# A change to a kernel

A Trainium2 kernel in raw Bass. Each change is traced through the code before it is run; then its result is given, and at the end why.

## The inputs

The reference program's inputs, by name, type and shape:

~~~text
x: float32 [1250, 768]
src: int32 [41250]
dst: int32 [41250]
L0_gnn_Wsrc: float32 [2, 768, 768]
L0_gnn_bsrc: float32 [2, 768]
L0_gnn_Wdst: float32 [2, 768, 768]
L0_gnn_bdst: float32 [2, 768]
L0_gnn_attn: float32 [2, 8, 96]
L0_gnn_ln_w: float32 [2, 768]
L0_gnn_ln_b: float32 [2, 768]
L0_gnn_on_w: float32 [768]
L0_gnn_on_b: float32 [768]
L0_mix_W_qkv: float32 [768, 2304]
L0_mix_b_qkv: float32 [2304]
L0_mix_W_out: float32 [768, 768]
L0_mix_b_out: float32 [768]
L0_ffn_in_weight: float32 [384, 768]
L0_ffn_in_bias: float32 [384]
L0_ffn_out_weight: float32 [384, 768]
~~~

## The kernel

This version passes the check below. Parts that the changes do not touch are left out, as marked.

~~~python
from contextlib import ExitStack, contextmanager
import concourse.bass as bass
from concourse import mybir
F32, BF16, I32 = mybir.dt.float32, mybir.dt.bfloat16, mybir.dt.int32
ALU, ACT, AX = mybir.AluOpType, mybir.ActivationFunctionType, mybir.AxisListType
P = 128
N, D, E = 1250, 768, 41250
LAYERS, H = 2, 8
HD = D // H
NT = -(-N // P)
FULL = N // P
LAST = N - FULL * P
KC = D // P
HALF = D // 2
HK = P // H
HW = HD + 1
QUAD = 4
# ... lines 18 to 24 left out
UNROLL = 4
S = 32
QS = P // S
# ... lines 28 to 34 left out
SPLIT = 3
SP_ROWS = SPLIT * S
THIRD, THIRD_BITS = 171, 9
BANK = 512
# ... lines 39 to 51 left out
    def __init__(self, engine, sem, at=0):
        self.engine, self.sem, self.at = engine, sem, at
    def __call__(self, instruction):
        self.at = self.at + 1
# ... lines 56 to 58 left out
    def sb(name, shape, dtype=F32):
        return ctx.enter_context(nc.sbuf_tensor(name, shape, dtype))
# ... lines 61 to 75 left out
def rows_of(ap, t):
    return ap[:, bass.ds(t, 1), :].rearrange("p o d -> p (o d)")
# ... lines 78 to 82 left out
    def __init__(self, sb, name, sems, count=NT):
        self.count = count
        self.stats = sb(name + "_stats", [P, 2 * count, 6])
        self.mean = sb(name + "_mean", [P, count])
        self.dev = sb(name + "_dev", [P, count, 4])
        self.var = sb(name + "_var", [P, count])
        self.rstd = sb(name + "_rstd", [P, count])
        self.work = sb(name + "_work", [P, count])
        self.stats_done, self.order, self.applied = sems
# ... lines 92 to 116 left out
        for _ in range(ROOT_STEPS):
# ... lines 118 to 240 left out
        at = j * NM
# ... lines 242 to 253 left out
        ident=sb("ident", [P, P]),
        iota_p=sb("iota_p", [P, 1]),
        node_of=sb("node_of", [P, 1]),
        split_of=sb("split_of", [P, 1]),
# ... lines 258 to 263 left out
        src_index=sb("src_index", [P, NM + UNROLL, G], I32),
# ... lines 265 to 278 left out
        table=dram("table", [NT * P, TX]),
# ... lines 280 to 282 left out
def by_head(ap):
    return ap.rearrange("p (g h r) -> p h g r", h=H, r=QUAD)
# ... lines 285 to 294 left out
def places_of(nc, engine, places, m, macros, count=NS):
# ... lines 296 to 305 left out
    def __init__(self, nc, sb):
        self.room = sb("ah_room", [P, 2 * G * TX])
        self.w_src, self.w_loaded = self.room[:, 0:KC * D].rearrange("p (c n) -> p c n", c=KC), nc.alloc_semaphore("ah_w_loaded")
        self.rows = [self.room[:, b * G * TX:(b + 1) * G * TX].rearrange("p (j x) -> p j x", j=G) for b in range(2)]
        self.place = [sb(f"ah_place{b}", [SP_ROWS, ME], BF16) for b in range(2)]
        self.index = [sb(f"ah_index{b}", [P, G], I32) for b in range(UNROLL)]
        self.attn_rows, self.attn_size, self.attn_sign = sb("ah_attn_rows", [KC, P]), sb("ah_attn_size", [P, KC]), sb("ah_attn_sign", [P, KC])
        self.cont_b, self.ends = sb("ah_cont_b", [P, 1], BF16), sb("ah_ends", [P, 2])
        self.pair_sign, self.sign_mask = sb("ah_pair_sign", [P, KC]), sb("ah_sign_mask", [P, KC, H])
# ... lines 315 to 317 left out
        def sb(name, shape, dtype=F32):
            return ctx.enter_context(nc.sbuf_tensor(f"{name}_{layer}", shape, dtype))
# ... lines 320 to 322 left out
        index, attn_size, pair_sign, sign_mask = ahead.index, ahead.attn_size, ahead.pair_sign, ahead.sign_mask
        place = [*ahead.place, *(sb(f"at_place{b}", [SP_ROWS, ME], BF16) for b in range(2, UNROLL))]
        relu = [sb(f"at_relu{c}", [P, ME]) for c in range(KC)]
        flags = [sb(f"at_flags{b}", [P, 2, P], BF16) for b in range(UNROLL)]
        left = [sb(f"at_left{b}", [P, P]) for b in range(2)]
        right, shifted = sb("at_right", [P, P]), sb("at_shifted", [P, P])
# ... lines 329 to 334 left out
        reached, known, apart = sb("at_reached", [P, 1]), sb("at_known", [P, 1]), sb("at_apart", [P, 1])
# ... lines 336 to 338 left out
        turned = [psum(f"at_turned{c}") for c in range(BANKS)]
# ... lines 340 to 344 left out
        local_loaded, flags_loaded, gathered = (
            sems[len(AT_SIGNALS) + k * UNROLL:len(AT_SIGNALS) + (k + 1) * UNROLL] for k in range(3))
# ... lines 347 to 581 left out
                def copy_index(m, b):
                    dve.tensor_copy(index[b][:], rows_of(src_index, m)).then_inc(index_ready, 1)
# ... lines 584 to 659 left out
CUTS = [(at, min(CUT, NT * P - at)) for at in range(0, NT * P, CUT)]
assert CUT <= BANK
class TileLists:
    def __init__(self, keep, sb):
        self.start, self.first = sb("mx_start", [P, NS + 1]), sb("ix_first", [P, NS + 1])
        self.size, self.size_i, self.none = sb("ix_size", [P, NS]), sb("ix_size_i", [P, NS], I32), sb("ix_none", [P, NS])
        self.tile_no, self.step_to = sb("ix_tile_no", [P, COLS]), sb("ix_step", [P, NS - 1])
        self.passed, self.share = sb("ix_passed", [P, COLS, NS - 1]), sb("ix_share", [P, COLS, NS - 1])
        self.split_i, self.quarter = sb("ix_split_i", [P, 1], I32), sb("ix_quarter", [P, COLS], I32)
        self.blk, self.blk_i, self.shift = sb("ix_blk", [P, COLS]), sb("ix_blk_i", [P, COLS], I32), sb("ix_shift", [P, COLS])
        self.base, self.base_i = sb("ix_base", [P, COLS]), sb("ix_base_i", [P, COLS], I32)
        self.base_made, self.lists_made = keep(["ix_base_made", "ix_lists_made"])
# ... lines 672 to 683 left out
        start, first, size, size_i, none, tile_no, step_to = self.start, self.first, self.size, self.size_i, self.none, self.tile_no, self.step_to
# ... lines 685 to 711 left out
def load_and_mix(keep, lists, first_ps, turn_bias, query_products, query_exp, take_query, bias_turned, x, src, dst, W_qkv, b_qkv, nodes_t, kv, wq, q_bias, wq_loaded, q_bias_loaded, nc, nodes, ident, iota_p, node_of, split_of, iota_row,
                 row_valid, head_mask, head_rows, quarter_mask, src_pad, dst_pad, unsorted, **_):
    with ExitStack() as ctx:
        sb = allocator(nc, ctx)
# ... lines 716 to 722 left out
        here, after, falls = sb("mx_here", [EP, ER]), sb("mx_after", [EP, ER]), sb("mx_falls", [EP, ER])
# ... lines 724 to 726 left out
        turned = first_ps[:].rearrange("p b n -> p (b n)")
        key_ps = ctx.enter_context(nc.psum_tensor("mx_key_ps", [P, 2, BANK], F32))
        value_ps = ctx.enter_context(nc.psum_tensor("mx_value_ps", [P, 2, BANK], F32))
        kv_ps = ctx.enter_context(nc.psum_tensor("mx_kv_ps", [P, 2, BANK], F32))
# ... lines 731 to 738 left out
        w_loaded = [keep([f"mx_w_loaded{s}{half}" for half in range(2)]) for s in range(2)]
# ... lines 740 to 827 left out
                def product(t, s, ps, taken, done):
                    if t:
                        pe.wait_ge(taken, t)
                    for half in range(2):
                        if t == 0:
                            pe.wait_ge(w_loaded[s][half], 16)
                        for c in range(KC):
                            last = pe.matmul(ps[:, half, 0:HALF], nodes_t[:, c, t * P:(t + 1) * P], w[s][:, c, half * HALF:(half + 1) * HALF],
                                             start=c == 0, stop=c == KC - 1)
                    last.then_inc(done, 1)
# ... lines 838 to 966 left out
ROWS = 4
def mix_queries_out_and_index(keep, lists, first_ps, room, query, query_products, query_exp, take_query, q_done, q_ready, ahead, Wsrc, W_qkv, kv, wq, wq_loaded, out_loads, x, dst, w_out, out_bias, offset, out_loaded, mixed_t, x_mix, late_mixed, nc, ident, iota_p, node_of, split_of, iota_row, src_index,
                      dst_local, first_dst, still_first, block_of, sum_of, src_pad, dst_pad, local_rows, global_rows, run_flags, block_list, **_):
    with ExitStack() as ctx:
        sb = allocator(nc, ctx)
# ... lines 972 to 974 left out
        before = sb("ix_before", [1, 1])
# ... lines 976 to 985 left out
        row, same, near, diff = (sb("ix_" + s, [1, NM, G]) for s in ("row", "same", "near", "diff"))
        spare = sb("ix_spare", [1, G])
        runs = sb("ix_runs", [P, COLS, 2, P], BF16)
        banks = ctx.enter_context(nc.psum_tensor("mx_banks", [P, 6, BANK], F32))
        num_ps, den_ps = ([banks[:, 2 * k + b, :] for b in range(2)] for k in range(2))
        out_ps, ps = [banks[:, 4:6, :], first_ps[:]], banks[:, 0:3, :]
        zeroed, pair_ready, weighed, out_taken, q_order = keep(["mx2_" + s for s in (
            "zeroed", "pair_ready", "weighed", "out_taken", "order")])
        CH = len(CUTS)
        STEPS = PAIRS * CH
# ... lines 996 to 1000 left out
        gathered = nc.alloc_semaphore("ix_gathered")
# ... lines 1002 to 1221 left out
def turned_nodes(sums):
    return sums[:].rearrange("p s d -> p (s d)")[:, 0:NT * D].rearrange("p (c n) -> p c n", c=KC)
def mix(keep, ahead, sums, Wsrc, x, src, dst, W_qkv, b_qkv, W_out, b_out, on_b, k):
    nc = k["nc"]
    with ExitStack() as ctx:
        sb = allocator(nc, ctx)
# ... lines 1228 to 1230 left out
        first_ps = ctx.enter_context(nc.psum_tensor("mx_first_ps", [P, 2, BANK], F32))
# ... lines 1232 to 1236 left out
        def query_products(pe, k):
# ... lines 1238 to 1240 left out
            for c in range(KC):
                last = pe.matmul(first_ps[:, k % 2, 0:size], wq[f % 2][:, c, :], nodes_t[:, c, at:at + size], start=c == 0, stop=c == KC - 1)
# ... lines 1243 to 1247 left out
        def query_exp(act, k):
            f, size = k // len(CUTS), CUTS[k % len(CUTS)][1]
# ... lines 1250 to 1255 left out
        def take_query(dve, k):
            f, size = k // len(CUTS), CUTS[k % len(CUTS)][1]
# ... lines 1258 to 1264 left out
        w_out, out_bias, offset = sb("mx_wo", [P, KC, D]), sb("mx_bo", [P, D]), sb("mx_offset", [P, D])
# ... lines 1266 to 1271 left out
class RowNorms:
    def __init__(self, nc, sb, name, parts, kinds):
        self.exponent, self.order, self.rooted = sb(name + "_exponent", [P, kinds * max(n for _, n in parts)]), nc.alloc_semaphore(name + "_order"), nc.alloc_semaphore(name + "_rooted")
        self.parts, self.kinds, self.width = parts, kinds, max(n for _, n in parts)
        self.total, self.centre = (sb(f"{name}_{s}", [P, kinds * NT]) for s in ("total", "centre"))
        shape = [P, len(parts) + kinds - 1, kinds * self.width]
        self.spread, self.rstd = sb(name + "_spread", shape), sb(name + "_rstd", shape)
        self.var = sb(name + "_var", shape[0:1] + shape[2:])
    def column(self, ap, t, kind):
        return ap[:, kind * NT + t:kind * NT + t + 1]
    def place(self, ap, t, kind):
        for g, (first, n) in enumerate(self.parts):
# ... lines 1284 to 1287 left out
        return next(g for g, (first, n) in enumerate(self.parts) if first <= t < first + n)
# ... lines 1289 to 1296 left out
    def ready(self, engine, t, kind=0):
        engine.wait_ge(self.rooted, self.part_of(t) * self.kinds + kind + 1)
    def scales(self, step, part, kind=0):
# ... lines 1300 to 1305 left out
class Settle:
    def __init__(self, nc, sb, psum, name, layer, sums, nodes, ident, ln_w, ln_b, norms, spare_ps=None, spared=0):
        self.spare_ps, self.spared = spare_ps, spared
        self.norms, self.parts = norms, norms.parts
        self.layer, self.sums, self.nodes, self.ident, self.ln_w, self.ln_b = layer, sums, nodes, ident, ln_w, ln_b
        self.gain, self.offset = sb(name + "_gain", [P, D]), sb(name + "_offset", [P, D])
        self.mean = [sb(f"{name}_mean{b}", [P, D]) for b in range(2)]
        self.bent = [sb(f"{name}_bent{b}", [P, D]) for b in range(2)]
        self.junk = sb(name + "_junk", [P, D])
        self.inverse = sb(name + "_inverse", [P, H])
        self.moved_ps = psum
        (self.loaded, self.moved, self.order, self.averaged, self.below, self.exp_done, self.lifted, self.settled, self.centred, self.squared,
         self.shrunk, self.finished) = (nc.alloc_semaphore(f"{name}_{s}") for s in (
             "loaded", "moved", "order", "averaged", "below", "exp_done", "lifted", "settled", "centred", "squared", "shrunk", "finished"))
    def target(self, t):
        return self.spare_ps if self.spare_ps is not None and t < self.spared and t % 2 else self.moved_ps
    def load(self, sp):
        sp.dma_start(self.gain[:], self.ln_w[self.layer:self.layer + 1, :].broadcast_to([P, D])).then_inc(self.loaded, 16)
        sp.dma_start(self.offset[:], self.ln_b[self.layer:self.layer + 1, :].broadcast_to([P, D])).then_inc(self.loaded, 16)
    def move(self, pe, t):
        if t >= (2 if self.spare_ps is not None and t < self.spared else 1):
            pe.wait_ge(self.averaged, t - 1 if self.spare_ps is not None and t < self.spared else t)
        for k in range(HH):
            for m in range(HM):
                for q in range(QS):
                    last = pe.matmul(self.target(t)[q * S:(q + 1) * S, k, m * HW:(m + 1) * HW], self.ident[:, m * S:(m + 1) * S],
                                     self.sums[:, q * NT + t, k * HW:(k + 1) * HW], start=True, stop=True)
        last.then_inc(self.moved, 1)
# ... lines 1334 to 1365 left out
    def square(self, act, t):
# ... lines 1367 to 1369 left out
        act.activation(self.junk[:], self.nodes[:, t, :], ACT.Square, bias=self.norms.centre_of(t), accum_out=self.norms.spread_of(t)).then_inc(self.squared, 1)
# ... lines 1371 to 1373 left out
    def close(self, dve, t, total=None):
        dve.wait_ge(self.shrunk, t + 1)
        self.norms.ready(dve, t)
        dve.scalar_tensor_tensor(self.nodes[:, t, :], self.nodes[:, t, :], self.norms.rstd_of(t), self.offset[:], ALU.mult, ALU.add,
                                 accum_out=total).then_inc(self.finished, 1)
TURN_PARTS = ((0, 1), (1, 2), (3, 2), (5, 2), (7, 2), (9, 1))
# ... lines 1380 to 1385 stand in the diff
    return ap.rearrange("p (g x) -> p g x", x=H * QUAD)[:, :, half * H * QUAD // 2:(half + 1) * H * QUAD // 2]
def turnover(layer, ahead, Wsrc, bsrc, Wdst, bdst, attn, ln_w, ln_b, sums, dst_rows, worn, index_ready, place_ready, local_loaded, gathered, nc, ident, split_of, local_rows, nodes, table, head_mask,
             src_index, run_flags, global_rows, **_):
    with ExitStack() as ctx:
        sb = allocator(nc, ctx)
        name = f"pr{layer}"
        room = sums[:].rearrange("p s d -> p (s d)")[:, 0:KC * D]
        w_src, bias = ahead.w_src, [sb(f"{name}_b{s}", [P, D]) for s in range(2)]
        if layer:
            w_dst = room.rearrange("p (c n) -> p c n", c=KC)
            slots = dst_rows[:].rearrange("p s d -> p (s d)").bitcast(F32).rearrange("p (q t c n) -> p q t c n", q=QS, t=NT, n=P)
            node_t = [slots[:, 0:2, t] for t in range(NT)]
        else:
            w_dst = sb(name + "_w_dst", [P, KC, D])[:]
            node_t = [turned_nodes(sums)[:, :, t * P:(t + 1) * P].rearrange("p (q c) n -> p q c n", q=2) for t in range(NT)]
        attn_lin, prod = sb(name + "_attn_lin", [P, D]), sb(name + "_prod", [P, D])
        src_row = [ahead.room[:, KC * D + b * TX:KC * D + (b + 1) * TX] for b in range(2)]
        parts = [sb(f"{name}_parts{b}", [P, SPLIT, D], BF16) for b in range(2)]
        turned = ctx.enter_context(nc.psum_tensor(name + "_turned", [P, 2 * BANK], F32))
        ps = [ctx.enter_context(nc.psum_tensor(f"{name}_ps{b}", [P, 2, BANK], F32)) for b in range(2)]
        moved_ps = ctx.enter_context(nc.psum_tensor(name + "_moved_ps", [P, 2, BANK], F32))
        (dst_w_loaded, attn_loaded, attn_ready, bias_loaded, turned_done, node_t_ready, product_done, product_taken, row_ready, order,
         split_ready, split_done, ones_made) = (nc.alloc_semaphore(f"{name}_{s}") for s in (
             "dst_w_loaded", "attn_loaded", "attn_ready", "bias_loaded", "turned_done", "node_t_ready", "product_done",
             "product_taken", "row_ready", "order", "split_ready", "split_done", "ones_made"))
# ... lines 1411 to 1416 stand in the diff
        held = KC * D if layer else NT * D
        flat = sums[:].rearrange("p s d -> p (s d)")
        def buffer(i):
            return node_t[i % NT]
        with nc.Block() as block:
            @block.gpsimd
            def _(pool):
                for signal in worn:
                    pool.sem_clear(signal)
                pool.sem_inc(fresh, 1)
# ... lines 1427 to 1434 left out
                for c in range(KC):
                    pool.dma_start(ahead.attn_rows[c:c + 1, :], attn.rearrange("l h d -> (l h d)")[layer * D:(layer + 1) * D]
                                 .rearrange("(h c g r) -> c g h r", c=KC, g=HK // QUAD, r=QUAD)[c:c + 1]).then_inc(attn_rows_loaded, 16)
                for j in range(G):
                    quarter, first, last = slice(j * S, (j + 1) * S), 1 + j * NM * P, (j + 1) * NM * P
                    pool.dma_start(ahead.cont_b[quarter], run_flags[0:1, j, 0:1].broadcast_to([S, 1])).then_inc(ends_loaded, 16)
                    for k, at in enumerate((first, last)):
                        pool.dma_start(ahead.ends[quarter, k:k + 1], global_rows[at:at + 1].rearrange("(o e) -> o e", o=1).broadcast_to([S, 1])).then_inc(ends_loaded, 16)
                if settle:
                    for turn in range(2, TURNS - 1):
                        scale(turn)
                    pool.wait_ge(settle.moved, NT)
                    scale(TURNS - 1)
# ... lines 1448 to 1454 stand in the diff
                        pool.sem_inc(rest_cleared, 1)
                        pool.indirect_dma_start(ahead.rows[b][:, j, :], None, table,
                                                bass.IndirectOffsetOnAxis(ahead.index[b][:, j:j + 1], 0)).then_inc(gathered[b], 16)
                if settle:
# ... lines 1459 to 1474 stand in the diff
                    load_w(w_src, Wsrc, ahead.w_loaded)
                sp.dma_start(prod[:], attn.rearrange("l h d -> l (h d)")[layer:layer + 1, :].broadcast_to([P, D])).then_inc(attn_loaded, 16)
                for s, b in enumerate((bsrc, bdst)):
                    sp.dma_start(bias[s][:], b[layer:layer + 1, :].broadcast_to([P, D])).then_inc(bias_loaded, 16)
                if settle:
# ... lines 1480 to 1483 left out
                    for t in range(5, NT):
                        store(t)
                else:
                    load_w(w_dst, Wdst, dst_w_loaded)
                    for t in range(NT):
                        store(t)
# ... lines 1490 to 1499 stand in the diff
                    sp.wait_ge(parts_moved[b], MOVES * NT // 2)
            @block.scalar
            def _(act):
                def copy_turned(i):
                    act.wait_ge(turned_done, i + 1)
                    act.activation(buffer(i), turned[:, 0:D].rearrange("p (q c n) -> p q c n", q=2, n=P), ACT.Copy).then_inc(node_t_ready, 1)
                def split(t):
                    if t > 1:
                        act.wait_ge(parts_moved[t % 2], MOVES * (t // 2))
# ... lines 1509 to 1515 stand in the diff
                if settle:
                    settle.bend(act, 0)
                    settle.square(act, 0)
                    settle.bend(act, 1)
                    for turn in range(TURNS):
                        first, second, third = (turned_in(turn + k) for k in range(3))
# ... lines 1522 to 1530 left out
                        for t in third[0:1]:
                            settle.bend(act, t)
                else:
                    scale_attn()
                for t in range(NT):
# ... lines 1536 to 1542 stand in the diff
                    pe.wait_ge(settle.finished, t + 1)
                    if t:
                        pe.wait_ge(node_t_ready, t)
                    for c in range(KC):
                        last = pe.transpose(turned[:, c * P:(c + 1) * P], nodes[:, t, c * P:(c + 1) * P], ident[:])
                    last.then_inc(turned_done, 1)
                def product(i, w, between=None):
                    if settle and i < NT:
                        pe.wait_ge(node_t_ready, i + 1)
                    if i > 1:
                        pe.wait_ge(product_taken, i - 1)
                    if settle and i == 1:
                        pe.wait_ge(settle.averaged, settle.spared)
                    for half in range(2):
# ... lines 1557 to 1563 stand in the diff
                    coming = turned_in(turn)
                    turn_tile(coming[0])
                    if turn == 0:
                        settle.move(pe, MOVED_FIRST)
                        pe.wait_ge(ahead.w_loaded, 16 * (layer + 1))
                    for n, t in enumerate(coming):
# ... lines 1570 to 1575 left out
                        product(t, w_src, between)
                if settle:
                    for t in range(MOVED_FIRST):
                        settle.move(pe, t)
                    for turn in range(TURNS):
# ... lines 1581 to 1593 stand in the diff
                def add_bias(i, row, offset, ready=()):
                    for half in range(2):
                        heads = slice(half * H // 2, (half + 1) * H // 2)
                        dve.wait_ge(product_done, 2 * i + half + 1)
                        step(dve.tensor_tensor(by_head(row[:, 0:D])[:, heads], ps[i % 2][:, half, 0:HALF].rearrange("p (h g r) -> p h g r", h=H // 2, r=QUAD),
                                               offset[:, half * HALF:(half + 1) * HALF].rearrange("p (h g r) -> p h g r", h=H // 2, r=QUAD), ALU.add))
# ... lines 1600 to 1624 stand in the diff
                    step(dve.tensor_scalar(sign[:], turned_attn, 0.0, None, ALU.is_ge))
                    step(dve.tensor_scalar(sign[:], sign[:], 2.0, -1.0, ALU.mult, ALU.add))
                    for from_, c in JOINED:
                        step(dve.tensor_tensor(ahead.pair_sign[:, c:c + 1], sign[:, from_:from_ + 1], sign[:, c:c + 1], ALU.mult))
                    for c in range(KC):
                        step(dve.tensor_scalar(ahead.sign_mask[:, c, :], head_mask[:], sign[:, c:c + 1], 1.0 - SLOPE, ALU.mult, ALU.mult))
                for b in range(2):
                    dve.memset(src_row[b][:, D:TX], 1.0).then_inc(ones_made, 1)
                dve.wait_ge(ones_made, 2)
                if settle:
# ... lines 1635 to 1641 left out
                    for turn in range(TURNS + 1):
# ... lines 1643 to 1651 left out
                        for t in behind[0:1]:
                            source(t)
                        for t in coming:
                            settle.add(dve, t)
                        for t in behind[1:2]:
                            source(t)
# ... lines 1658 to 1679 stand in the diff
    with ExitStack() as ctx:
        sb = allocator(nc, ctx)
        gain = sb("fi_gain", [P, D])
        y = sb("fi_y", [P, NT, D])
        w_in_rows = sb("fi_w_in_rows", [P, HC, D])
# ... lines 1685 to 1687 left out
        bias = sb("fi_bias", [P, HC])
        shift = sb("fi_shift", [P, NT])
        junk = [sb(f"fi_junk{b}", [P, D]) for b in range(2)]
        node_t = [sb(f"fi_node_t{b}", [P, KC, P]) for b in range(2)]
        hidden = [sb(f"fi_hidden{b}", [P, HC, P]) for b in range(2)]
        turned = ctx.enter_context(nc.psum_tensor("fi_turned", [P, 2 * BANK], F32))
        hidden_ps = [ctx.enter_context(nc.psum_tensor(f"fi_hidden_ps{b}", [P, BANK], F32)) for b in range(2)]
        out_ps = ctx.enter_context(nc.psum_tensor("fi_out_ps", [P, 2, BANK], F32))
        moved_ps = ctx.enter_context(nc.psum_tensor("fi_moved_ps", [P, 2, BANK], F32))
# ... lines 1697 to 1706 left out
        settle = Settle(nc, sb, moved_ps, "se", LAYERS - 1, sums, nodes, ident, ln_w, ln_b, norms, out_ps, AHEAD)
        SETTLED, SUMMED, SCALED = range(3)
        LAST_OF = len(LAST_PARTS) - 1
        def tiles(part):
            return range(2 * part, 2 * part + 2) if 0 <= part < len(LAST_PARTS) else ()
        with nc.Block() as block:
# ... lines 1713 to 1727 left out
            def _(sp):
# ... lines 1729 to 1742 left out
                sp.dma_start(bias[:], in_bias.rearrange("(c p) -> p c", p=P), allow_slow_non_contiguous=True).then_inc(w_out_loaded, 16)
                for g in range(1, LAST_OF):
                    load_y(g)
                for t in range(NT):
                    n = P if t < FULL else LAST
                    sp.wait_ge(added, 2 * t + 2)
                    sp.dma_start(out[t * P:t * P + n, :], y[0:n, t, :]).then_inc(stored, 16)
                sp.wait_ge(stored, 16 * NT)
            @block.scalar
            def _(act):
# ... lines 1753 to 1764 left out
                def normalize(t):
                    act.wait_ge(scaled, t // 2 + 1)
                    act.activation(nodes[:, t, :], y[:, t, :], ACT.Identity, bias=shift[:, t:t + 1], scale=norms.rstd_of(t, SCALED)).then_inc(node_ready, 1)
# ... lines 1768 to 1818 left out
            def _(pe):
                def turn_node(t):
# ... lines 1821 to 1823 left out
                    for c in range(KC):
                        last = pe.transpose(turned[:, c * P:(c + 1) * P], nodes[:, t, c * P:(c + 1) * P], ident[:])
                    last.then_inc(turned_done, 1)
                def hide(t):
# ... lines 1828 to 1830 left out
                    for n in range(HC):
                        for c in range(KC):
                            last = pe.matmul(hidden_ps[t % 2][:, n * P:(n + 1) * P], w_in[:, c, n * P:(n + 1) * P], node_t[t % 2][:, c, :],
                                             start=c == 0, stop=c == KC - 1)
                    last.then_inc(hidden_done, 1)
                def put_out(t):
                    pe.wait_ge(hidden_ready, HC * (t + 1))
                    for half in range(2):
# ... lines 1839 to 1842 left out
                        for c in range(HC):
                            last = pe.matmul(out_ps[:, half, 0:HALF], hidden[t % 2][:, c, :], w_out[:, c, half * HALF:(half + 1) * HALF],
# ... lines 1845 to 1965 left out
        sums = allocator(nc, ctx)("sums", [P, NS + G - 1, HH * HW])
# ... lines 1967 to 1970 left out
            dst_rows = inner.enter_context(nc.sbuf_tensor("dst_rows", [P, NS, D], BF16, side="right"))
            for layer in range(LAYERS):
                turnover(layer, ahead, Wsrc, bsrc, Wdst, bdst, attn, ln_w, ln_b, sums, dst_rows, worn=sems[0:-UNROLL] if layer else worn,
                         index_ready=sems[AT_SIGNALS.index("index_ready")], place_ready=sems[AT_SIGNALS.index("place_ready")],
# ... lines 1975 to 1998 left out
~~~

## The check

Each version is built for the chip and then run in the instruction-level simulator with its race detector on. The run must end, and the outputs must be finite and agree with the reference within bounds. A version can fail by a data race, a semaphore race, a deadlock, NaN or inf, wrong values, a read of memory that it has not written, or a refusal by the build. The simulator fills memory that was never written with NaN and refuses most reads of bytes that still belong to an earlier tile. The race detector takes semaphore waits and drains, with what follows from them, as order. Queue order serves between TensorE's matmuls and transposes, except in the row-tile case below; on another engine it does not order a compute instruction's write after an earlier compute instruction's read, whatever the distance. It also counts as data races, when nothing orders them, two engines on one PSUM bank and 32-partition quadrant, reads included; two matmuls from different row tiles of one tiling mode into one bank and quadrant; and two Pool instructions in which different Q7 cores both read or both write the same 16 partitions, the cores being counted from each operand's start partition. A wait on an engine's compute instruction covers its earlier compute instructions. Most reads of SBUF or PSUM bytes last written under another tensor's name are refused, padding included.

## Change 1, to the kernel above

~~~diff
--- before.py
+++ after.py
@@ -1380,6 +1380,109 @@
 TURNS = len(TURN_PARTS)
 MOVED_FIRST = sum(TURN_PARTS[1])
 assert sum(n for _, n in TURN_PARTS) == NT
+PAIR_TILES, ALONE_TILES = tuple((t, t + 1) for t in range(0, NT - 2, 2)), (NT - 2, NT - 1)
+SOURCE_ORDER = (*ALONE_TILES, *(t for one, two in PAIR_TILES for t in (two, one)))
+DEST_ORDER = (*(t for one, two in PAIR_TILES for t in (two, one)), *ALONE_TILES)
+PIECES, STEPS = 7, 8
+HALF_C = KC // 2
+class Halves:
+    def __init__(self, nc, sb, name, dst_rows, node_t, banks):
+        slots = dst_rows[:].rearrange("p s d -> p (s d)").bitcast(F32).rearrange("p (q t x) -> p q t x", q=QS, t=NT)
+        self.node_t, self.banks = node_t, banks
+        chunks = [slots[:, q, t, :] for t in range(NT - 4) for q in range(2)]
+        spare = [slots[:, q, t, :] for t in range(NT - 4, NT - 2) for q in range(2)] + [slots[:, q, t, :] for t in ALONE_TILES for q in range(QS)]
+        self.w_sums = [[side[n * HALF_C:(n + 1) * HALF_C] for n in range(4)] for side in (chunks, spare)]
+        self.node_sums = [[slots[:, q, t, :].rearrange("p (c n) -> p c n", c=HALF_C) for t, q in ((two, 2), (two, 3), (one, 2), (one, 3))]
+                          for one, two in PAIR_TILES]
+        self.first, self.second, self.third = (sb(f"{name}_part{k}", [P, HALF]) for k in range(3))
+        self.apart = sb(name + "_apart", [P, HALF])
+        self.w_summed, self.nodes_summed, self.piece_done, self.piece_taken = (
+            nc.alloc_semaphore(f"{name}_{signal}") for signal in ("w_summed", "nodes_summed", "piece_done", "piece_taken"))
+    def sum_weights(self, step, side, w):
+        dve = step.engine
+        t1, t2, t3, t4 = self.w_sums[side]
+        for c in range(HALF_C):
+            w11, w12 = w[:, c, 0:HALF], w[:, c, HALF:]
+            w21, w22 = w[:, HALF_C + c, 0:HALF], w[:, HALF_C + c, HALF:]
+            step(dve.tensor_tensor(t1[c], w12, w11, ALU.subtract))
+            step(dve.tensor_tensor(t2[c], w22, t1[c], ALU.subtract))
+            step(dve.tensor_tensor(t3[c], w22, w12, ALU.subtract))
+            step(dve.tensor_tensor(t4[c], w21, t2[c], ALU.subtract))
+        dve.sem_inc(self.w_summed, 1)
+    def sum_nodes(self, step, pair):
+        dve = step.engine
+        one, two = (self.node_t[t] for t in PAIR_TILES[pair])
+        s1, s2, s3, s4 = self.node_sums[pair]
+        step(dve.tensor_tensor(s1, two[:, 0], two[:, 1], ALU.add))
+        step(dve.tensor_tensor(s2, s1, one[:, 0], ALU.subtract))
+        step(dve.tensor_tensor(s3, one[:, 0], two[:, 0], ALU.subtract))
+        step(dve.tensor_tensor(s4, one[:, 1], s2, ALU.subtract))
+        dve.sem_inc(self.nodes_summed, 1)
+    def multiply(self, pe, side, pair, w):
+        k = side * len(PAIR_TILES) + pair
+        a, b, d, e = self.banks[k % 2]
+        one, two = (self.node_t[t] for t in PAIR_TILES[pair])
+        s1, s2, s3, s4 = ([each[:, c] for c in range(HALF_C)] for each in self.node_sums[pair])
+        t1, t2, t3, t4 = self.w_sums[side]
+        x11, x12, x21, x22 = ([x[:, half, c] for c in range(HALF_C)] for x in (one, two) for half in range(2))
+        w11, w21 = ([w[:, half * HALF_C + c, 0:HALF] for c in range(HALF_C)] for half in range(2))
+        w22 = [w[:, HALF_C + c, HALF:] for c in range(HALF_C)]
+        def piece(into, left, right):
+            for c in range(HALF_C):
+                last = pe.matmul(into, left[c], right[c], start=c == 0, stop=c == HALF_C - 1)
+            last.then_inc(self.piece_done, 1)
+        if k > 1:
+            pe.wait_ge(self.piece_taken, STEPS * (k - 1))
+        piece(a, x11, w11)
+        pe.wait_ge(self.w_summed, side + 1)
+        pe.wait_ge(self.nodes_summed, pair + 1)
+        piece(b, s2, t2)
+        piece(d, s1, t1)
+        pe.wait_ge(self.piece_taken, STEPS * k + 1)
+        piece(a, x12, w21)
+        pe.wait_ge(self.piece_taken, STEPS * k + 2)
+        piece(b, s3, t3)
+        piece(e, x22, t4)
+        pe.wait_ge(self.piece_taken, STEPS * k + 5)
+        piece(d, s4, w22)
+    def opening(self, step, side, pair, offset):
+        dve, k = step.engine, side * len(PAIR_TILES) + pair
+        a, b, d, e = self.banks[k % 2]
+        dve.wait_ge(self.piece_done, PIECES * k + 1)
+        step(dve.tensor_tensor(self.first[:], a, offset[:, HALF:], ALU.add))
+        dve.sem_inc(self.piece_taken, 1)
+        dve.wait_ge(self.piece_done, PIECES * k + 2)
+        step(dve.tensor_tensor(self.second[:], b, self.first[:], ALU.add))
+        dve.sem_inc(self.piece_taken, 1)
+    def middle(self, step, side, pair, row_one, row_two):
+        dve, k = step.engine, side * len(PAIR_TILES) + pair
+        a, b, d, e = self.banks[k % 2]
+        step(dve.tensor_tensor(self.first[:], self.first[:], self.apart[:], ALU.add))
+        dve.wait_ge(self.piece_done, PIECES * k + 4)
+        step(dve.tensor_tensor(half_of(row_one, 0), by_rows(a), by_rows(self.first[:]), ALU.add))
+        dve.sem_inc(self.piece_taken, 1)
+        dve.wait_ge(self.piece_done, PIECES * k + 5)
+        step(dve.tensor_tensor(self.third[:], b, self.second[:], ALU.add))
+        dve.sem_inc(self.piece_taken, 1)
+        step(dve.tensor_tensor(half_of(row_two, 1), by_rows(d), by_rows(self.third[:]), ALU.add))
+        step(dve.tensor_tensor(self.second[:], d, self.second[:], ALU.add))
+        dve.sem_inc(self.piece_taken, 1)
+        step(dve.tensor_tensor(self.third[:], self.third[:], self.apart[:], ALU.add))
+        dve.sem_inc(self.piece_taken, 1)
+    def closing_two(self, step, side, pair, row_two):
+        dve, k = step.engine, side * len(PAIR_TILES) + pair
+        dve.wait_ge(self.piece_done, PIECES * k + 6)
+        step(dve.tensor_tensor(half_of(row_two, 0), by_rows(self.banks[k % 2][3]), by_rows(self.third[:]), ALU.add))
+        dve.sem_inc(self.piece_taken, 1)
+    def closing_one(self, step, side, pair, row_one):
+        dve, k = step.engine, side * len(PAIR_TILES) + pair
+        dve.wait_ge(self.piece_done, PIECES * k + 7)
+        step(dve.tensor_tensor(half_of(row_one, 1), by_rows(self.banks[k % 2][2]), by_rows(self.second[:]), ALU.add))
+        dve.sem_inc(self.piece_taken, 1)
+def half_of(row, half):
+    return by_head(row[:, 0:D])[:, half * H // 2:(half + 1) * H // 2]
+def by_rows(ap):
+    return ap.rearrange("p (h g r) -> p h g r", h=H // 2, r=QUAD)
 def turned_in(turn):
     return range(TURN_PARTS[turn][0], sum(TURN_PARTS[turn])) if 0 <= turn < TURNS else ()
 def heads_half(ap, half):
@@ -1411,6 +1514,12 @@
         row_stored, parts_moved = ([nc.alloc_semaphore(f"{name}_{s}{b}") for b in range(2)] for s in ("row_stored", "parts_moved"))
         settle = Settle(nc, sb, moved_ps, f"se{layer}", layer - 1, sums, nodes, ident, ln_w, ln_b, RowNorms(nc, sb, name + "_norms", TURN_PARTS, 1), ps[1], 3) if layer else None
         dst_row = settle.junk if layer else sb(name + "_dst_row", [P, D])
+        halves = None if layer else Halves(nc, sb, name, dst_rows, node_t, (
+            [ps[b][:, half, 0:HALF] for b in range(2) for half in range(2)],
+            [*(moved_ps[:, half, 0:HALF] for half in range(2)), *(turned[:, half * BANK:half * BANK + HALF] for half in range(2))]))
+        sources, dests = (SOURCE_ORDER, DEST_ORDER) if halves else (range(NT), range(NT))
+        dst_row_of = [dst_row, prod] if halves else [dst_row, dst_row]
+        turned_attn = moved_ps[:, 0, BANK - KC:]
         attn_rows_loaded, attn_turned, ends_loaded, fresh, rest_cleared, sums_cleared = (nc.alloc_semaphore(f"{name}_{s}") for s in (
             "attn_rows_loaded", "attn_turned", "ends_loaded", "fresh", "rest_cleared", "sums_cleared"))
         MOVES = QS * 16
@@ -1448,7 +1557,10 @@
                 pool.memset(flat[:, held:], 0.0).then_inc(rest_cleared, 1)
                 for b in range(2):
                     pool.wait_ge(row_stored[b], 16 * NT // 2)
-                pool.wait_ge(product_done, 2 * NT)
+                if halves:
+                    pool.wait_ge(halves.piece_done, PIECES * len(PAIR_TILES))
+                else:
+                    pool.wait_ge(product_done, 2 * NT)
                 pool.wait_ge(index_ready, UNROLL)
                 for b in range(2):
                     for j in range(G):
@@ -1459,16 +1571,21 @@
                     pool.wait_ge(product_done, 4 * NT)
                     pool.memset(flat[:, 0:held], 0.0).then_inc(sums_cleared, 1)
                 else:
-                    for t in range(NT):
-                        pool.wait_ge(product_done, 2 * (NT + t + 1))
+                    for pair, tiles in enumerate(PAIR_TILES):
+                        pool.wait_ge(halves.piece_done, PIECES * (len(PAIR_TILES) + pair + 1))
+                        for t in tiles:
+                            pool.memset(turned_nodes(sums)[:, :, t * P:(t + 1) * P], 0.0).then_inc(sums_cleared, 1)
+                    for n, t in enumerate(ALONE_TILES):
+                        pool.wait_ge(product_done, 2 * (len(ALONE_TILES) + n + 1))
                         pool.memset(turned_nodes(sums)[:, :, t * P:(t + 1) * P], 0.0).then_inc(sums_cleared, 1)
             @block.sync
             def _(sp):
                 def load_w(into, w, loaded):
                     sp.dma_start(into, w[layer].rearrange("(c p) n -> p c n", p=P)).then_inc(loaded, 16)
-                def store(t):
-                    sp.wait_ge(row_ready, t + 1)
-                    sp.dma_start(table[t * P:(t + 1) * P, :], src_row[t % 2][:]).then_inc(row_stored[t % 2], 16)
+                def store(n):
+                    t = sources[n]
+                    sp.wait_ge(row_ready, n + 1)
+                    sp.dma_start(table[t * P:(t + 1) * P, :], src_row[n % 2][:]).then_inc(row_stored[n % 2], 16)
                 if settle:
                     settle.load(sp)
                 if settle:
@@ -1490,10 +1607,10 @@
                 sp.wait_ge(fresh, 1)
                 for b in range(2):
                     sp.dma_start(ahead.place[b][:], local_rows[b:b + 1].rearrange("o j e -> o (j e)").broadcast_to([SP_ROWS, ME])).then_inc(local_loaded[b], 16)
-                for t in range(NT):
-                    sp.wait_ge(split_done, 2 * (SPLIT * t + SPLIT))
-                    for q in range(QS if t + 1 < NT else QS // 2):
-                        sp.dma_start(dst_rows[0:SP_ROWS, t + q * NT, :], parts[t % 2][q * S:(q + 1) * S, :, :]).then_inc(parts_moved[t % 2], 16)
+                for n, t in enumerate(dests):
+                    sp.wait_ge(split_done, 2 * (SPLIT * n + SPLIT))
+                    for q in range(QS if n + 1 < NT else QS // 2):
+                        sp.dma_start(dst_rows[0:SP_ROWS, t + q * NT, :], parts[n % 2][q * S:(q + 1) * S, :, :]).then_inc(parts_moved[n % 2], 16)
                 sp.wait_ge(ends_loaded, 16 * 3 * G)
                 for b in range(2):
                     sp.wait_ge(row_stored[b], 16 * NT // 2)
@@ -1509,7 +1626,7 @@
                     for s in range(SPLIT):
                         for half in range(2):
                             act.wait_ge(split_ready, 2 * (SPLIT * t + s) + half + 1)
-                            act.activation(heads_half(parts[t % 2][:, s, :], half), heads_half(dst_row[:], half), ACT.Copy).then_inc(split_done, 1)
+                            act.activation(heads_half(parts[t % 2][:, s, :], half), heads_half(dst_row_of[t % 2][:], half), ACT.Copy).then_inc(split_done, 1)
                 def scale_attn():
                     act.wait_ge(attn_loaded, 16)
                     act.activation(by_head(attn_lin[:]), prod[:].rearrange("p (h g r) -> p h g r", h=H, r=QUAD), ACT.Copy, scale=SLOPE).then_inc(attn_ready, 1)
@@ -1536,7 +1653,7 @@
                     split(t)
                 act.wait_ge(split_done, 2 * SPLIT * NT)
                 for q in range(QS // 2, QS):
-                    act.dma_start(dst_rows[0:SP_ROWS, NT - 1 + q * NT, :], parts[(NT - 1) % 2][q * S:(q + 1) * S, :, :]).then_inc(parts_moved[(NT - 1) % 2], 16)
+                    act.dma_start(dst_rows[0:SP_ROWS, dests[-1] + q * NT, :], parts[(NT - 1) % 2][q * S:(q + 1) * S, :, :]).then_inc(parts_moved[(NT - 1) % 2], 16)
             @block.tensor
             def _(pe):
                 def turn_tile(t):
@@ -1557,7 +1674,14 @@
                         if half and between:
                             between()
                         for c in range(KC):
-                            last = pe.matmul(ps[i % 2][:, half, 0:HALF], buffer(i)[:, c // (KC // 2), c % (KC // 2)], w[:, c, half * HALF:(half + 1) * HALF],
+                            last = pe.matmul(ps[i % 2][:, half, 0:HALF], buffer(i)[:, c // HALF_C, c % HALF_C], w[:, c, half * HALF:(half + 1) * HALF],
+                                             start=c == 0, stop=c == KC - 1)
+                        last.then_inc(product_done, 1)
+                def lone_product(n, w):
+                    tile = node_t[ALONE_TILES[n % 2]]
+                    for half in range(2):
+                        for c in range(KC):
+                            last = pe.matmul(ps[n % 2][:, half, 0:HALF], tile[:, c // HALF_C, c % HALF_C], w[:, c, half * HALF:(half + 1) * HALF],
                                              start=c == 0, stop=c == KC - 1)
                         last.then_inc(product_done, 1)
                 def first_pass(turn):
@@ -1581,13 +1705,23 @@
                         first_pass(turn)
                 else:
                     pe.wait_ge(ahead.w_loaded, 16 * (layer + 1))
-                    for t in range(NT):
-                        product(t, w_src)
+                    lone_product(0, w_src)
+                    lone_product(1, w_src)
+                    pe.wait_ge(product_taken, len(ALONE_TILES))
+                    for pair in range(len(PAIR_TILES)):
+                        halves.multiply(pe, 0, pair, w_src)
                 pe.wait_ge(dst_w_loaded, 16)
                 pe.wait_ge(attn_rows_loaded, 16 * KC)
-                pe.transpose(moved_ps[:, 0, 0:KC], ahead.attn_rows[:], ident[0:KC, 0:KC]).then_inc(attn_turned, 1)
-                for t in range(NT):
-                    product(NT + t, w_dst)
+                pe.transpose(turned_attn, ahead.attn_rows[:], ident[0:KC, 0:KC]).then_inc(attn_turned, 1)
+                if settle:
+                    for t in range(NT):
+                        product(NT + t, w_dst)
+                else:
+                    for pair in range(len(PAIR_TILES)):
+                        halves.multiply(pe, 1, pair, w_dst)
+                    pe.wait_ge(halves.piece_taken, STEPS * (2 * len(PAIR_TILES) - 1))
+                    lone_product(2, w_dst)
+                    lone_product(3, w_dst)
             @block.vector
             def _(dve):
                 step, settling = Link(dve, order), Link(dve, settle.order) if settle else None
@@ -1600,25 +1734,63 @@
                         for signal in ready:
                             dve.sem_inc(signal, 1)
                     dve.sem_inc(product_taken, 1)
-                def source(t):
-                    row = src_row[t % 2]
-                    if t > 1:
-                        dve.wait_ge(row_stored[t % 2], 16 * (t // 2))
-                    add_bias(t, row, bias[0])
+                def stored(n):
+                    if n > 1:
+                        dve.wait_ge(row_stored[n % 2], 16 * (n // 2))
+                def linear_part(n):
+                    row = src_row[n % 2]
                     step(dve.tensor_tensor(prod[:], row[:, 0:D], attn_lin[:], ALU.mult))
                     step(dve.tensor_reduce(row[:, D + 1::QUAD], by_head(prod[:]), AX.XY, ALU.add))
                     dve.sem_inc(row_ready, 1)
+                def source(t):
+                    stored(t)
+                    add_bias(t, src_row[t % 2], bias[0])
+                    linear_part(t)
+                def split_up(n):
+                    for s in range(SPLIT - 1):
+                        for half in range(2):
+                            dve.wait_ge(split_done, 2 * (SPLIT * n + s) + half + 1)
+                            rest = heads_half(dst_row_of[n % 2][:], half)
+                            step(dve.tensor_tensor(rest, rest, heads_half(parts[n % 2][:, s, :], half), ALU.subtract))
+                            dve.sem_inc(split_ready, 1)
                 def destination(t):
                     add_bias(NT + t, dst_row, bias[1], (split_ready,))
-                    for s in range(SPLIT - 1):
-                        for half in range(2):
-                            dve.wait_ge(split_done, 2 * (SPLIT * t + s) + half + 1)
-                            rest = heads_half(dst_row[:], half)
-                            step(dve.tensor_tensor(rest, rest, heads_half(parts[t % 2][:, s, :], half), ALU.subtract))
-                            dve.sem_inc(split_ready, 1)
+                    split_up(t)
                     dve.wait_ge(split_done, 2 * (SPLIT * t + SPLIT))
+                def spare_sums(offset):
+                    step(dve.tensor_tensor(halves.apart[:], offset[:, 0:HALF], offset[:, HALF:], ALU.subtract))
+                def source_pair(pair):
+                    at = len(ALONE_TILES) + 2 * pair
+                    halves.opening(step, 0, pair, bias[0])
+                    if pair + 1 < len(PAIR_TILES):
+                        halves.sum_nodes(step, pair + 1)
+                    stored(at + 1)
+                    stored(at)
+                    halves.middle(step, 0, pair, src_row[1], src_row[0])
+                    halves.closing_two(step, 0, pair, src_row[0])
+                    linear_part(at)
+                    halves.closing_one(step, 0, pair, src_row[1])
+                    linear_part(at + 1)
+                def destination_pair(pair):
+                    at = 2 * pair
+                    if pair:
+                        dve.wait_ge(split_done, 2 * SPLIT * at)
+                    halves.middle(step, 1, pair, dst_row_of[1], dst_row_of[0])
+                    halves.closing_two(step, 1, pair, dst_row_of[0])
+                    dve.sem_inc(split_ready, 2)
+                    split_up(at)
+                    halves.closing_one(step, 1, pair, dst_row_of[1])
+                    dve.sem_inc(split_ready, 2)
+                    if pair + 1 < len(PAIR_TILES):
+                        halves.opening(step, 1, pair + 1, bias[1])
+                    split_up(at + 1)
+                def lone_destination(n):
+                    at = 2 * len(PAIR_TILES) + n
+                    dve.wait_ge(split_done, 2 * SPLIT * (at - 1))
+                    add_bias(len(ALONE_TILES) + n, dst_row_of[n], bias[1], (split_ready,))
+                    split_up(at)
                 def turn_attn():
-                    size, sign, turned_attn = ahead.attn_size, ahead.attn_sign, moved_ps[:, 0, 0:KC]
+                    size, sign = ahead.attn_size, ahead.attn_sign
                     dve.wait_ge(attn_turned, 1)
                     step(dve.tensor_scalar(size[:], turned_attn, -1.0, None, ALU.mult))
                     step(dve.tensor_tensor(size[:], turned_attn, size[:], ALU.max))
@@ -1658,22 +1830,49 @@
                         for t in later[0:1]:
                             take(t)
                 else:
+                    dve.wait_ge(ahead.w_loaded, 16)
+                    halves.sum_weights(step, 0, w_src)
+                    halves.sum_nodes(step, 0)
                     dve.wait_ge(bias_loaded, 32)
                     dve.wait_ge(attn_ready, 1)
-                    for t in range(NT):
-                        source(t)
-                destination(0)
-                dve.wait_ge(fresh, 1)
-                for b in range(UNROLL):
-                    dve.tensor_copy(ahead.index[b][:], rows_of(src_index, b)).then_inc(index_ready, 1)
-                destination(1)
-                turn_attn()
-                destination(2)
-                for b in range(2):
-                    dve.wait_ge(local_loaded[b], 16)
-                    dve.tensor_scalar(ahead.place[b][:], ahead.place[b][:], split_of[0:SP_ROWS], None, ALU.is_equal).then_inc(place_ready, 1)
-                for t in range(3, NT):
-                    destination(t)
+                    spare_sums(bias[0])
+                    source(0)
+                    source(1)
+                    dve.wait_ge(dst_w_loaded, 16)
+                    for pair in range(len(PAIR_TILES)):
+                        source_pair(pair)
+                        if pair == 0:
+                            halves.sum_weights(step, 1, w_dst)
+                    spare_sums(bias[1])
+                    halves.opening(step, 1, 0, bias[1])
+                def copy_index():
+                    dve.wait_ge(fresh, 1)
+                    for b in range(UNROLL):
+                        dve.tensor_copy(ahead.index[b][:], rows_of(src_index, b)).then_inc(index_ready, 1)
+                def first_places():
+                    for b in range(2):
+                        dve.wait_ge(local_loaded[b], 16)
+                        dve.tensor_scalar(ahead.place[b][:], ahead.place[b][:], split_of[0:SP_ROWS], None, ALU.is_equal).then_inc(place_ready, 1)
+                if settle:
+                    destination(0)
+                    copy_index()
+                    destination(1)
+                    turn_attn()
+                    destination(2)
+                    first_places()
+                    for t in range(3, NT):
+                        destination(t)
+                else:
+                    copy_index()
+                    destination_pair(0)
+                    turn_attn()
+                    destination_pair(1)
+                    first_places()
+                    destination_pair(2)
+                    destination_pair(3)
+                    lone_destination(0)
+                    lone_destination(1)
+                    dve.wait_ge(split_done, 2 * SPLIT * NT)
 LAST_PARTS = tuple((t, 2) for t in range(0, NT, 2))
 AHEAD = 6
 def finish(on_w, in_weight, in_bias, out_weight, W_out, out, ln_w, ln_b, sums, nc, ident, nodes, x_mix, late_mixed, **_):
~~~

### Trace

1. Hunks, in order.
- `Halves`: seven-product multiply for tile pairs. Its sums live in `dst_rows` slots; it adds four [P, 384] SBUF tensors, four semaphores and two sets of four banks.
- Setup: `banks` is ps[0]/ps[1] for even k, and `moved_ps` (2 banks) plus `turned` (2 banks) for odd k. There are new tile orders, `prod` becomes a second destination row, and `turned_attn` becomes `moved_ps[:, 0, BANK - KC:]`.
- Pool: waits on `piece_done`, memsets per pair.
- SP and ACT: stores and moves follow `sources` and `dests`.
- PE: layer 0 runs two lone products, four pairs, the attention transpose, four pairs, then two lone products.
- DVE: `source_pair`, `destination_pair`, `lone_destination`, with `copy_index`, `turn_attn` and `first_places` placed among them.

2. Is the algebra right? S1=x21+x22, S2=S1-x11, S3=x11-x21, S4=x12-S2; T1=w12-w11, T2=w22-T1, T3=w22-w12, t4=w21-T2.
- `first` = P1+biasR and `second` = P6+`first`. Then `first` += biasL-biasR.
- row_one half 0 = x12·w21 + P1 + biasL, correct.
- `third` = P7+`second`; row_two half 1 adds P5, which is C22.
- `second` += P5, then + S4·w22 gives C12.
- `third`+`apart`+x22·t4 gives C21, the negated T4 supplying the minus sign.

The values agree.

3. Do the counts within one k fit? `piece_done` per k: a=7k+1, b=7k+2, d=7k+3, a again=7k+4, b again=7k+5, e=7k+6, d again=7k+7. `piece_taken`: opening gives 8k+1 and 8k+2; middle gives 8k+3 to 8k+6; the closings give 8k+7 and 8k+8.
- The second write of a waits for 8k+1, after DVE's read of a.
- The second write of b waits for 8k+2.
- The second write of d waits for 8k+5, after both reads of d.
- At k=2, PE waits for 8, so k=0 is finished; at k=7 it waits for 48, which is k=5 finished.

No cycle appears, and the products themselves share no bank with a DVE read of the same k.

4. Slots in `dst_rows`: NS = 40 slots of 768 bf16 are 4·10·384 fp32, so the view fits. Side 0 sums occupy q 0,1 of tiles 0..5 (12 chunks). Side 1 sums occupy q 0,1 of tiles 6,7 and all of 8,9 (4+8=12). Node sums take q 2,3 of tiles 0..7.
- Could a move of split rows overwrite a live operand? For pair 0, tile 1 is moved after `closing_two`, that is after 7k+6. Its slots hold S1 and S2, whose products are done. S4 is at (one, 3), and tile one moves only after `closing_one`.
- For pair 3, tile 7 holds the end of side 1's T1 and the start of T2, both last used at k=7 before piece 6.

Closed by `DEST_ORDER` and the `piece_done` waits.

5. Rows and stores. `source_pair(0)` has at=2: `stored(3)` and `stored(2)` wait for 16 on each semaphore. row_two is `src_row[0]`, and `sources[2]` is tile 1. The last pair has at=8 and `sources[8]`=7, `sources[9]`=6. `row_ready` reaches 10. For destinations, pair 1 waits for `split_done` 2·3·2=12 before rewriting either row, and lone n=0 (at=8) waits for 42, which covers row 0's split 6. These agree.

6. Handover of banks. After two lone products, PE waits for `product_taken` 2 before k=0 writes ps. Before lone products 2 and 3, PE waits for `piece_taken` 56, so k=6, the last user of ps, is finished. Pool's pair memsets wait for 35, 42, 49 and 56 pieces; the lone ones wait for `product_done` 6 and 8. All are reached.

7. The transpose: `pe.transpose(turned_attn, ...)` writes columns 506 to 511 of `moved_ps` bank 0, on all 128 partitions. That bank is also `a` of odd k, because `banks[1]` begins with `moved_ps[:, half, 0:HALF]`. Does this write meet DVE's reads of k=3? PE's last wait in k=3 is `piece_taken` 29, past 27 where a was last read. This write is ordered. The pieces write columns 0 to 383, so the six values survive; the Trainium skill's PSUM page says `first_mm` clears bits, not data.

8. Who uses the bank while DVE reads `turned_attn`? DVE's layer 0 order is `destination_pair(0)`, then `turn_attn()`. The first ends with `halves.opening(step, 1, pair + 1, bias[1])` for pair 1, hence k = 1·4+1 = 5, an odd k. That opening waits for `piece_done` 36 and 37, reads a and b, and raises `piece_taken` to 41 and 42. Only then come `split_up(1)` and `turn_attn()`.
On PE, k=5 continues: P5 into d, then `pe.wait_ge(self.piece_taken, STEPS * k + 1)`, i.e. 41, then `piece(a, x12, w21)`, three matmuls into `moved_ps[:, 0, 0:384]`. The 41 has already been given when `turn_attn` begins.

9. Could some wait order that piece against the reads? `turn_attn` starts with `dve.wait_ge(attn_turned, 1)`, met by the transpose before k=4. Apart from `step`'s waits on DVE's own instructions, `split_up(1)` waits only on `split_done`, raised by ACT, whose `split` waits on `split_ready` and, for t > 1, `parts_moved`. DVE's wait for `piece_done` 39, the piece in question, stands in `middle` of `destination_pair(1)`, after `turn_attn`. In the other direction, PE needs only 41 and never waits for the end of `turn_attn`. `tensor_scalar(size[:], turned_attn, ...)`, the max and the `is_ge` all read that bank. Nothing orders them with the matmuls.

10. Do disjoint columns save it? No. The Trainium skill's PSUM page states that a TensorE write and a VectorE read collide on a bank × 32-partition quadrant even at disjoint columns. All four quadrants are shared here.

11. Remaining places. Layer 1 keeps its original products; `moved_ps` there is no product bank, so moving the columns adds no such meeting. In layer 0, `first_places` touches only SBUF. `prod` as a destination row is last read by `linear_part` on DVE, completed through `step`. New operands are fp32 SBUF or PSUM reads by VectorE with at most one PSUM input each, which is legal.

12. Weighing: algebra, counts, slots and orders hold. The unordered sharing of `moved_ps` bank 0 between k=5's fourth piece and `turn_attn` follows from the printed waits on every run. The forecast is a data race in the form of a PSUM bank conflict.

Verdict before the run: it fails with a data race (chance of passing: 4 in 100).

### Result

The version failed with a data race.

~~~text
PsumBankConflict: PSUM bank conflict (core 0): DVE READ(pr0_moved_ps) and the earlier PE WRITE(pr0_moved_ps) both use PSUM bank 6, partitions 0-31, and nothing orders them: the earlier instruction is PE instruction #767 and engine DVE is only synchronized with PE instructions through #761.
Prior Instruction I-3172 :  PE Matmult out=[dt.float32@pr0_moved_ps_set:[[1024, 128], [1, 384]]] in=[dt.float32@pr0_w_dst_set+3840:[[4608, 128], [1, 384]], dt.float32@sums_set+6656:[[8342, 128], [1, 128]]] start_tensor_calc=False stop_tensor_calc=True tile_size=(128, 128) tile_position=(0, 0)  update:S[pr0_piece_done]++1
Current Instruction I-3652 : DVE TensorScalarPtr wait:S[pr0_attn_turned]>=1 out=[dt.float32@ah_attn_size_set:[[6, 128], [1, 6]]] in=[dt.float32@pr0_moved_ps_set+506:[[1024, 128], [1, 6]], -1] op0=AluOpType.mult reverse0=False op1=AluOpType.bypass reverse1=False apply_transpose=False is_tensor_scalar_addr=False is_scalar_tensor_tensor=False is_tensor_tensor_scan=False negate_second_output=False  update:S[pr0_order]++1
~~~

## Trying a fix

Steps 8 and 9 found it: PE #767 ends k=5's fourth piece in `moved_ps` bank 0, while `turn_attn` reads columns 506 on. DVE's wait for 37 pieces covers only through #761. Reading before `destination_pair(0)` supplies the order: k=4 cannot end without `piece_taken` 37.

~~~diff
--- before.py
+++ after.py
@@ -1865,6 +1865,6 @@
                 else:
                     copy_index()
+                    turn_attn()
                     destination_pair(0)
-                    turn_attn()
                     destination_pair(1)
                     first_places()
~~~

Before `destination_pair(0)` `piece_taken` stands at 34, so PE can issue only k=4's pieces in `ps`, never k=5's in `moved_ps`. The reads precede increment 37 on DVE, each completed through `step`. The transpose precedes k=4 and needs nothing from `turn_attn`, so no cycle arises. No count or space changes. What remains is a fault hidden behind the first, in the later destination pairs or in the numerics; the recount of slots and waits finds none. Chance of passing: 88 in 100.

The patched version passed the check.

The pass confirms that no read of `turned_attn` now meets an unordered product and that no second fault that the check can see hid behind the first; the patched version was not run on a chip. That each read is complete before increment 37 rests on `Link`, whose `__call__` is printed only in part. The patch cures the fault. It gives up an overlap: the last two copies of ACT's `split(1)` can no longer run beside `turn_attn`, and k = 4's last piece waits for it. With `turn_attn` left in its old place, a PE wait for its end just before k = 5's fourth piece would also do. Placed before all of k = 5, that wait would deadlock, because the `opening` ahead of `turn_attn` waits for pieces 36 and 37.

## Why change 1 failed

The deciding rule is bank × quadrant whatever the columns; it stands in the Trainium skill's PSUM page and in the check. Before the change the layer 0 products wrote only `ps`, so nothing but the transpose wrote `moved_ps` there and the read needed only `attn_turned`. That page reports error 1004 and wrong reads on trn2 when the accesses overlap. Whether they overlap here is not run.

The trace in hindsight. The forecast was right. Steps 8 to 10 decided it.

Step 9 is false where it says PE "never waits for the end of `turn_attn`". PE's later `pe.wait_ge(self.piece_taken, STEPS * k + 5)`, 45 for k = 5, is raised in `middle` of `destination_pair(1)`, after `turn_attn`. It comes after the fourth piece, so the race stands.

Step 3's last clause is false as worded: DVE reads the same banks a, b, d and e that the products of that k write. What holds is that the counts order each of those reads against the writes.

Step 4 takes NS as 40, whose definition is left out; the message's row of 8342 elements fits it with G = 4 and HH = 2, also not printed.

To carry over. When a change makes a bank that held a small parked result into a product bank, check that every read of that result is ordered against each product's write there in the same 32-partition quadrants; separate columns do not help.
